# Indirect DMA, register loads and register-addressed operands tried at the head of the feed-forward phase

A Trainium2 kernel in raw Bass, reviewed for correctness before it was run.

## The reference

~~~python
import numpy as np
import jax
import jax.numpy as jnp
def _softmax(x, axis=-1):
    return jax.nn.softmax(x, axis=axis)
def _gelu(x):
    return jax.nn.gelu(x, approximate=True)
def _silu(x):
    return jax.nn.silu(x)
def _sigmoid(x):
    return jax.nn.sigmoid(x)
def _layernorm(x, axis=-1, eps=1e-05):
    m = jnp.mean(x, axis=axis, keepdims=True)
    v = jnp.var(x, axis=axis, keepdims=True)
    return (x - m) / jnp.sqrt(v + eps)
def _scatter_add(tgt, idx, src, axis=0):
    return tgt.at[idx].add(src)
def _segment_sum(src, seg, n):
    return jax.ops.segment_sum(src, seg, n)
kernel_name = 'mk_decoder_preln_d1_seqx_r4_e53241'
def setup_inputs(seed: int=0):
    np.random.seed(seed)
    _w = jnp.asarray
    def _rec_inputs():
        import jax
        import jax.numpy as jnp
        _rk = jax.random.key(seed)
        x = -0.0002928 + 1 * jax.random.normal(jax.random.fold_in(_rk, 1), (8, 512, 256), jnp.float32)
        _lenS = 512 - jax.random.randint(jax.random.fold_in(_rk, 7), (8,), 0, max(1, 512 // 4) + 1, jnp.int32)
        _lenS2 = 1601 - jax.random.randint(jax.random.fold_in(_rk, 8), (8,), 0, max(1, 1601 // 4) + 1, jnp.int32)
        _ctx_1024P = jax.random.normal(jax.random.fold_in(_rk, 11), (8, 16, 256), jnp.float32)
        _ctx_1024c = jax.random.dirichlet(jax.random.fold_in(_rk, 511), 0.3 * jnp.ones((16,), jnp.float32), (8, 1601))
        _ctx_1024t = jnp.einsum('bsk,bkd->bsd', _ctx_1024c, _ctx_1024P)
        _ctx_1024t = _ctx_1024t * jax.lax.rsqrt(jnp.mean(jnp.square(_ctx_1024t)) + 1e-12) * 0.953939
        ctx_1024 = -0.000191848 + 0.999787 * (_ctx_1024t + 0.3 * jax.random.normal(jax.random.fold_in(_rk, 611), (8, 1601, 256), jnp.float32))
        return (x, ctx_1024)
    x, ctx_1024 = _rec_inputs()
    def _L0_attn_setup():
        import jax, jax.numpy as jnp
        import numpy as np
        B, T, C, NH = (8, 256, 256, 16)
        HD = C // NH
        EPS = 1e-05
        def _decay_mask(nh, t, dtype):
            gamma = 1.0 - 2.0 ** (-5.0 - jnp.arange(nh, dtype=jnp.float32))
            idx = jnp.arange(t)
            diff = idx[:, None] - idx[None, :]
            mask = diff >= 0
            pow_ = gamma[:, None, None] ** jnp.where(mask, diff, 0).astype(jnp.float32)
            return (jnp.where(mask[None], pow_, 0.0).astype(dtype), gamma.astype(dtype))
        def _reference_tuple_inner(x, past_kv, W_qkv, gn_weight, gn_bias):
            b, t, c = x.shape
            nh = gn_weight.shape[0]
            hd = c // nh
            qkv = x @ W_qkv
            q, k, v = jnp.split(qkv, 3, axis=2)
            split_heads = lambda u: u.reshape(b, t, nh, hd).transpose(0, 2, 1, 3)
            q, k, v = (split_heads(q), split_heads(k), split_heads(v))
            decay, gamma = _decay_mask(nh, t, x.dtype)
            ret = jnp.einsum('bhtd,bhsd->bhts', q, k) * decay
            inner = jnp.einsum('bhts,bhsd->bhtd', ret, v)
            inner_decay = float(nh * hd)
            cross = jnp.einsum('bhtd,hde->bhte', q, past_kv) * inner_decay
            r = inner + cross
            current_kv = gamma[:, None, None] * past_kv + jnp.einsum('bhtd,bhte->bhde', k, v)
            current_kv = current_kv.mean(axis=0)
            y = r.transpose(0, 1, 3, 2)
            mu = y.mean(axis=(1, 2, 3), keepdims=True)
            var = y.var(axis=(1, 2, 3), keepdims=True)
            yn = (y - mu) * jax.lax.rsqrt(var + EPS)
            yn = yn * gn_weight[None, :, None, None] + gn_bias[None, :, None, None]
            out = yn.transpose(0, 3, 1, 2).reshape(b, t, c)
            return (out, current_kv)
        key = jax.random.key(seed)
        k1, k2, k3 = jax.random.split(key, 3)
        x = jax.random.normal(k1, (B, T, C), dtype=jnp.float32)
        past_kv = jax.random.normal(k2, (NH, HD, HD), dtype=jnp.float32) * 0.1
        W_qkv = jax.random.normal(k3, (C, 3 * C), dtype=jnp.float32) * 0.02
        gn_weight = jnp.ones((NH,), dtype=jnp.float32)
        gn_bias = jnp.zeros((NH,), dtype=jnp.float32)
        return {'x': x, 'past_kv': past_kv, 'W_qkv': W_qkv, 'gn_weight': gn_weight, 'gn_bias': gn_bias}
    _L0_attn_all = _L0_attn_setup()
    _L0_attn_in = {k: v for k, v in _L0_attn_all.items() if k in ('past_kv', 'W_qkv', 'gn_weight', 'gn_bias')}
    del _L0_attn_all
    def _L0_xattn_setup():
        import jax, jax.numpy as jnp
        import numpy as np
        D_MODEL = 256
        NUM_HEADS = 16
        DEPTH = D_MODEL // NUM_HEADS
        key = jax.random.key(seed)
        ks = jax.random.split(key, 10)
        B, T, C = (2, 512, 768)
        s = 1.0 / np.sqrt(D_MODEL)
        inp = {'x': jax.random.normal(ks[0], (B, T, D_MODEL), dtype=jnp.float32), 'context': jax.random.normal(ks[1], (B, C, D_MODEL), dtype=jnp.float32), 'Wq': jax.random.normal(ks[2], (D_MODEL, D_MODEL), dtype=jnp.float32) * s, 'bq': jnp.zeros((D_MODEL,), dtype=jnp.float32), 'Wk': jax.random.normal(ks[3], (D_MODEL, D_MODEL), dtype=jnp.float32) * s, 'bk': jnp.zeros((D_MODEL,), dtype=jnp.float32), 'Wv': jax.random.normal(ks[4], (D_MODEL, D_MODEL), dtype=jnp.float32) * s, 'bv': jnp.zeros((D_MODEL,), dtype=jnp.float32), 'Wo': jax.random.normal(ks[5], (D_MODEL, D_MODEL), dtype=jnp.float32) * s, 'bo': jnp.zeros((D_MODEL,), dtype=jnp.float32)}
        return inp
    _L0_xattn_all = _L0_xattn_setup()
    _L0_xattn_in = {k: v for k, v in _L0_xattn_all.items() if k in ('Wq', 'bq', 'Wk', 'bk', 'Wv', 'bv', 'Wo', 'bo')}
    del _L0_xattn_all
    def _L0_ffn_setup():
        import jax, jax.numpy as jnp
        import numpy as np
        H = 256
        I = 128
        E = 8
        K = 2
        SI = I * 2
        B, S = (2, 256)
        def _mlp(x, gw, uw, dw):
            return jax.nn.silu(x @ gw.T) * (x @ uw.T) @ dw.T
        key = jax.random.key(seed)
        ks = jax.random.split(key, 9)
        s = 0.02
        return {'x': jax.random.normal(ks[0], (B, S, H), jnp.float32), 'gate_w': jax.random.normal(ks[1], (E, H), jnp.float32) * s, 'lb_bias': jnp.zeros((E,), jnp.float32), 'expert_gate_w': jax.random.normal(ks[2], (E, I, H), jnp.float32) * s, 'expert_up_w': jax.random.normal(ks[3], (E, I, H), jnp.float32) * s, 'expert_down_w': jax.random.normal(ks[4], (E, H, I), jnp.float32) * s, 'shared_gate_w': jax.random.normal(ks[5], (SI, H), jnp.float32) * s, 'shared_up_w': jax.random.normal(ks[6], (SI, H), jnp.float32) * s, 'shared_down_w': jax.random.normal(ks[7], (H, SI), jnp.float32) * s}
    _L0_ffn_all = _L0_ffn_setup()
    _L0_ffn_in = {k: v for k, v in _L0_ffn_all.items() if k in ('gate_w', 'lb_bias', 'expert_gate_w', 'expert_up_w', 'expert_down_w', 'shared_gate_w', 'shared_up_w', 'shared_down_w')}
    del _L0_ffn_all
    return {'x': x, 'ctx_1024': ctx_1024, 'L0_attn_past_kv': _L0_attn_in['past_kv'], 'L0_attn_W_qkv': _L0_attn_in['W_qkv'], 'L0_attn_gn_weight': _L0_attn_in['gn_weight'], 'L0_attn_gn_bias': _L0_attn_in['gn_bias'], 'L0_xattn_Wq': _L0_xattn_in['Wq'], 'L0_xattn_bq': _L0_xattn_in['bq'], 'L0_xattn_Wk': _L0_xattn_in['Wk'], 'L0_xattn_bk': _L0_xattn_in['bk'], 'L0_xattn_Wv': _L0_xattn_in['Wv'], 'L0_xattn_bv': _L0_xattn_in['bv'], 'L0_xattn_Wo': _L0_xattn_in['Wo'], 'L0_xattn_bo': _L0_xattn_in['bo'], 'L0_ffn_gate_w': _L0_ffn_in['gate_w'], 'L0_ffn_lb_bias': _L0_ffn_in['lb_bias'], 'L0_ffn_expert_gate_w': _L0_ffn_in['expert_gate_w'], 'L0_ffn_expert_up_w': _L0_ffn_in['expert_up_w'], 'L0_ffn_expert_down_w': _L0_ffn_in['expert_down_w'], 'L0_ffn_shared_gate_w': _L0_ffn_in['shared_gate_w'], 'L0_ffn_shared_up_w': _L0_ffn_in['shared_up_w'], 'L0_ffn_shared_down_w': _L0_ffn_in['shared_down_w']}
def reference(x, ctx_1024, L0_attn_past_kv, L0_attn_W_qkv, L0_attn_gn_weight, L0_attn_gn_bias, L0_xattn_Wq, L0_xattn_bq, L0_xattn_Wk, L0_xattn_bk, L0_xattn_Wv, L0_xattn_bv, L0_xattn_Wo, L0_xattn_bo, L0_ffn_gate_w, L0_ffn_lb_bias, L0_ffn_expert_gate_w, L0_ffn_expert_up_w, L0_ffn_expert_down_w, L0_ffn_shared_gate_w, L0_ffn_shared_up_w, L0_ffn_shared_down_w):
    import jax
    import jax.numpy as jnp
    def _L0_attn_ref(x, past_kv, W_qkv, gn_weight, gn_bias):
        import jax, jax.numpy as jnp
        import numpy as np
        B, T, C, NH = (8, 256, 256, 16)
        HD = C // NH
        EPS = 1e-05
        def _decay_mask(nh, t, dtype):
            gamma = 1.0 - 2.0 ** (-5.0 - jnp.arange(nh, dtype=jnp.float32))
            idx = jnp.arange(t)
            diff = idx[:, None] - idx[None, :]
            mask = diff >= 0
            pow_ = gamma[:, None, None] ** jnp.where(mask, diff, 0).astype(jnp.float32)
            return (jnp.where(mask[None], pow_, 0.0).astype(dtype), gamma.astype(dtype))
        def _reference_tuple_inner(x, past_kv, W_qkv, gn_weight, gn_bias):
            b, t, c = x.shape
            nh = gn_weight.shape[0]
            hd = c // nh
            qkv = x @ W_qkv
            q, k, v = jnp.split(qkv, 3, axis=2)
            split_heads = lambda u: u.reshape(b, t, nh, hd).transpose(0, 2, 1, 3)
            q, k, v = (split_heads(q), split_heads(k), split_heads(v))
            decay, gamma = _decay_mask(nh, t, x.dtype)
            ret = jnp.einsum('bhtd,bhsd->bhts', q, k) * decay
            inner = jnp.einsum('bhts,bhsd->bhtd', ret, v)
            inner_decay = float(nh * hd)
            cross = jnp.einsum('bhtd,hde->bhte', q, past_kv) * inner_decay
            r = inner + cross
            current_kv = gamma[:, None, None] * past_kv + jnp.einsum('bhtd,bhte->bhde', k, v)
            current_kv = current_kv.mean(axis=0)
            y = r.transpose(0, 1, 3, 2)
            mu = y.mean(axis=(1, 2, 3), keepdims=True)
            var = y.var(axis=(1, 2, 3), keepdims=True)
            yn = (y - mu) * jax.lax.rsqrt(var + EPS)
            yn = yn * gn_weight[None, :, None, None] + gn_bias[None, :, None, None]
            out = yn.transpose(0, 3, 1, 2).reshape(b, t, c)
            return (out, current_kv)
        return _reference_tuple_inner(x, past_kv, W_qkv, gn_weight, gn_bias)[0]
    def _L0_xattn_ref(x, context, Wq, bq, Wk, bk, Wv, bv, Wo, bo):
        import jax, jax.numpy as jnp
        import numpy as np
        D_MODEL = 256
        NUM_HEADS = 16
        DEPTH = D_MODEL // NUM_HEADS
        B, T, D = x.shape
        C = context.shape[1]
        H, d = (NUM_HEADS, DEPTH)
        q = x @ Wq.T + bq
        k = context @ Wk.T + bk
        v = context @ Wv.T + bv
        q = q.reshape(B, T, H, d).transpose(0, 2, 1, 3)
        k = k.reshape(B, C, H, d).transpose(0, 2, 1, 3)
        v = v.reshape(B, C, H, d).transpose(0, 2, 1, 3)
        scores = jnp.einsum('bhtd,bhcd->bhtc', q, k) / jnp.sqrt(jnp.asarray(d, x.dtype))
        attn = jax.nn.softmax(scores, axis=-1)
        out = jnp.einsum('bhtc,bhcd->bhtd', attn, v)
        out = out.transpose(0, 2, 1, 3).reshape(B, T, D)
        return out @ Wo.T + bo
    def _L0_ffn_ref(x, gate_w, lb_bias, expert_gate_w, expert_up_w, expert_down_w, shared_gate_w, shared_up_w, shared_down_w):
        import jax, jax.numpy as jnp
        import numpy as np
        H = 256
        I = 128
        E = 8
        K = 2
        SI = I * 2
        B, S = (2, 256)
        def _mlp(x, gw, uw, dw):
            return jax.nn.silu(x @ gw.T) * (x @ uw.T) @ dw.T
        b, s, h = x.shape
        xf = x.reshape(-1, h)
        logits = xf @ gate_w.T + lb_bias
        scores = jax.nn.sigmoid(logits.astype(jnp.float32))
        topw, topi = jax.lax.top_k(scores, K)
        topw = (topw / (topw.sum(-1, keepdims=True) + 1e-08)).astype(x.dtype)
        out = jnp.zeros_like(xf)
        for e in range(E):
            m = topi == e
            sel = m.any(axis=-1)
            cnt = m.sum()
            wmean = (topw * m).sum() / jnp.maximum(cnt, 1).astype(topw.dtype)
            y = _mlp(xf, expert_gate_w[e], expert_up_w[e], expert_down_w[e])
            out = out + jnp.where(sel[:, None], y * wmean, jnp.zeros((), x.dtype))
        out = out.reshape(b, s, h)
        out = out + _mlp(x, shared_gate_w, shared_up_w, shared_down_w)
        return out
    x = x + _L0_attn_ref(_layernorm(x, axis=-1), L0_attn_past_kv, L0_attn_W_qkv, L0_attn_gn_weight, L0_attn_gn_bias)
    x = x + _L0_xattn_ref(_layernorm(x, axis=-1), ctx_1024, L0_xattn_Wq, L0_xattn_bq, L0_xattn_Wk, L0_xattn_bk, L0_xattn_Wv, L0_xattn_bv, L0_xattn_Wo, L0_xattn_bo)
    x = x + _L0_ffn_ref(_layernorm(x, axis=-1), L0_ffn_gate_w, L0_ffn_lb_bias, L0_ffn_expert_gate_w, L0_ffn_expert_up_w, L0_ffn_expert_down_w, L0_ffn_shared_gate_w, L0_ffn_shared_up_w, L0_ffn_shared_down_w)
    return x
_drawn_inputs = setup_inputs
def setup_inputs(seed=0):
    import zlib
    import numpy as np
    out = dict(_drawn_inputs(seed))
    spreads = {'L0_attn_gn_weight': (1.0, 0.2),
     'L0_attn_gn_bias': (0.0, 0.1),
     'L0_xattn_bq': (0.0, 0.564),
     'L0_xattn_bk': (0.0, 0.8),
     'L0_xattn_bv': (0.0, 0.1),
     'L0_xattn_bo': (0.0, 0.1),
     'L0_ffn_lb_bias': (0.0, 0.8)}
    factors = {'L0_ffn_gate_w': 8.0,
     'L0_ffn_expert_gate_w': 8.0,
     'L0_ffn_expert_up_w': 8.0,
     'L0_ffn_expert_down_w': 8.0,
     'L0_ffn_shared_gate_w': 5.412,
     'L0_ffn_shared_up_w': 5.309,
     'L0_ffn_shared_down_w': 5.338}
    for name, (base, spread) in spreads.items():
        noise = np.random.default_rng([zlib.crc32(name.encode()), seed]).standard_normal(out[name].shape)
        drawn = base * np.exp(spread * noise) if base else spread * noise
        out[name] = jnp.asarray(drawn.astype(out[name].dtype))
    for name, factor in factors.items():
        out[name] = (out[name] * factor).astype(out[name].dtype)
    return out
~~~

## The kernel before

This version passed the check below.

Parts that the change does not touch are left out, as marked.

~~~python
from contextlib import ExitStack
import numpy as np
import concourse.bass as bass
from concourse import mybir
F32 = mybir.dt.float32
BF16 = mybir.dt.bfloat16
F32R = mybir.dt.float32r
ALU = mybir.AluOpType
ACT = mybir.ActivationFunctionType
AX = mybir.AxisListType
P = 128
B, T, D, H = 8, 512, 256, 16
HD = D // H
TT = T // P
KT = D // P
HT = P // HD
NT = B * TT
S = 1601
SC = -(-S // P)
EPS = 1e-5
def widths(total, step):
    return [min(step, total - i) for i in range(0, total, step)]
R_BANKS = 6
SPLIT_PASSES = ((1, 0), (0, 1), (0, 0))
Y_BANKS = (7, 6)
R_ITEMS = 36
R_LINKS = 19
def retention(nc, x_all, ln2, io, cross_inputs):
    with ExitStack() as ctx:
        def sb(name, shape, dt=F32):
            return ctx.enter_context(nc.sbuf_tensor(name, shape, dt))
        def sem(name):
            return ctx.enter_context(nc.semaphore(name))
        ps = ctx.enter_context(nc.psum_tensor("r_ps", [P, 8, 512], F32))
# ... lines 35 to 85 left out
        NCONST = 10
        block = ctx.enter_context(nc.Block())
        @block.sync
        def _(sp):
            sp.dma_start(x_all[:, 0:TT, :], io["x"][0].rearrange("(n p) d -> p n d", p=P)).then_inc(x_loaded, 16)
            sp.dma_start(ident[:], io["ident"]).then_inc(ident_loaded, 16)
            sp.dma_start(wqkv[:], io["wqkv"].rearrange("(k p) n -> p k n", p=P)).then_inc(rw_loaded, 16)
            for t, name in ((kscale, "kscale"), (qdecay, "qdecay"), (headmask, "headmask"),
# ... lines 94 to 102 left out
        def _(pe):
# ... lines 104 to 125 left out
            def product(out_, lhs, rhs):
# ... lines 127 to 130 left out
                return m
            def batch(b, last=False):
                k = [0]
                start = KT + b * R_ITEMS
                first = isinstance(b, int) and b == 0
                def bank():
# ... lines 137 to 139 left out
                    return (KT + k[0] - 1) % R_BANKS
                pe.wait_ge(drained, start if first else start - 1)
                for part in range(2):
                    if part and not first:
# ... lines 144 to 246 left out
        @block.gpsimd
        def _(pool):
            nc.gpsimd.memset(vz[:], 0.0).then_inc(vz_zero, 1)
            pool.wait_ge(rw_rounded, 1)
            nc.gpsimd.tensor_tensor(w_parts[1][:], wqkv[:], w_parts[0][:], ALU.subtract).then_inc(rw_split, 1)
            pool.wait_ge(consts, 16 * NCONST)
            def decay_q(b):
                pool.wait_ge(drained, KT + b * R_ITEMS + KT)
                qd = qdecay[:].unsqueeze(2).broadcast_to([P, KT, TT, P])
                nc.gpsimd.tensor_tensor(qg[:].rearrange("p k (c t) -> p k c t", c=TT),
                                        qT[:].rearrange("p k (c t) -> p k c t", c=TT), qd,
                                        ALU.mult).then_inc(q_decayed, 1)
            def group_norm(b):
                pool.wait_ge(affine_ready, b + 1)
                nc.gpsimd.tensor_tensor(pool_carrier[:], ga[:], gbm[:], ALU.add)
                for f in range(KT):
                    nc.gpsimd.tensor_scalar(y[:, f, :], rT[:, f, :], ga[:, f:f + 1], gbm[:, f:f + 1],
                                            ALU.mult, ALU.add).then_inc(y_ready, 1)
            decay_q(0)
            with pool.Fori(1, B) as b:
# ... lines 267 to 270 left out
        def _(dve):
            steps = [0]
            base = [0]
            def link(ins):
                steps[0] += 1
                ins.then_inc(link_r, 1)
                dve.wait_ge(link_r, base[0] + steps[0])
            def carry_wait():
                nc.vector.memset(carrier[:], 0.0)
            def row_moments(b):
# ... lines 281 to 286 left out
                link(ins)
                nc.vector.tensor_scalar(var[:], lmv[:, :, 1], EPS, None, ALU.add).then_inc(var_ready, 1)
            def normalise_moments(b):
                dve.wait_ge(x_loaded, b * 16 + 16)
# ... lines 291 to 298 left out
            def second_moments(b):
                for half in range(2):
                    dve.wait_ge(y_filled, b * 2 + (half + 1))
                    xb = x_all[:, bass.ds(b * TT + 2 * half, 2), :]
                    nc.vector.tensor_tensor(xb, xb, ps[:, Y_BANKS[half], :].rearrange("p (t d) -> p t d", t=2),
                                            ALU.add).then_inc(x1_ready, 1)
                dve.wait_ge(x1_ready, b * 2 + 2)
                carry_wait()
# ... lines 307 to 312 left out
            def batch_moments(items):
# ... lines 314 to 317 left out
                nc.vector.scalar_tensor_tensor(out=rs2[:, 1:2], in0=rmv[:, 0:1], scalar=rmv[:, 0:1],
                                               in1=rmv[:, 1:2], op0=ALU.mult, op1=ALU.add).then_inc(stats_ready, 1)
            def batch_variance(b):
                dve.wait_ge(stats_filled, b + 1)
                link(nc.vector.tensor_copy(gs2[:], ps[:, R_BANKS, 0:2]))
                link(nc.vector.tensor_scalar(rmv[:, 0:1], gs2[:, 0:1], gs2[:, 0:1], None, ALU.mult))
                link(nc.vector.tensor_scalar(rmv[:, 1:2], gs2[:, 1:2], rmv[:, 0:1], EPS, ALU.subtract, ALU.add))
                nc.vector.tensor_copy(var[:], rmv[:, 1:2].broadcast_to([P, TT])).then_inc(var_ready, 1)
            def batch_affine(n):
                dve.wait_ge(std_ready, n)
# ... lines 328 to 331 left out
            def keep_xnT(f, o):
                link(nc.vector.tensor_copy(xnT[0][:, f, :], ps[:, o, :]))
                nc.vector.tensor_tensor(xnT[1][:, f, :], ps[:, o, :], xnT[0][:, f, :],
                                        ALU.subtract).then_inc(drained, 1)
            def batch(b, roots, first=False, last=False):
                k = [0]
                start = KT + b * R_ITEMS
# ... lines 339 to 363 left out
                def states(c):
                    for f in range(KT):
# ... lines 366 to 369 left out
                        else:
                            link(nc.vector.tensor_tensor(stmp[:], ps[:, o, 0:P], blockmask[:], ALU.mult))
                            nc.vector.scalar_tensor_tensor(out=state[:, c + 1, f, :], in0=state[:, c, f, :],
                                                           scalar=chunkdecay[:, f:f + 1], in1=stmp[:],
                                                           op0=ALU.mult, op1=ALU.add).then_inc(drained, 1)
                            dve.wait_ge(drained, start + k[0])
                def output(c):
# ... lines 377 to 431 left out
G = 4
GH = H // G
KPARTS = [1, 0, 0]
QPARTS = [0, 1, 0]
NB = len(KPARTS)
XR = NB * HD
MR = 2
ROWS = 64
PAIRS = GH // 2
FULL = S // 512
TAIL_AT = FULL * 512 - 1
TAIL = S - TAIL_AT
W_BANKS = 4
S_BANKS = 3
PIECE = 256
K_COLS = [(i * PIECE, w) for i, w in enumerate(widths(S, PIECE))]
Q_COLS = [(i * PIECE, w) for i, w in enumerate(widths(T, PIECE))]
NQ, NK = len(Q_COLS), len(K_COLS)
SPLITS = KT * NQ + KT * NK
WHOLE = 4
AHEAD = 4
NORM_CHUNK, SHIFT_CHUNK = 2, SC - 3
NEGM_AT = 320
BY_ACT = ("xnT", "q", "k", "v", "shift", "oT")
# ... lines 456 to 521 left out
PLANS = [work_of(b > 0, b < B - 1) for b in range(B)]
PROLOGUE = prologue_items()
END = [("norm", G - 1), ("oT", 0), ("oT", 1), ("wo", 0), ("wo", 1)]
ITEMS = [PROLOGUE] + [order(plan) for plan in PLANS] + [END]
STREAM = [item for items in ITEMS for item in items]
STARTS = [sum(len(items) for items in ITEMS[:n]) for n in range(len(ITEMS))]
CHUNKS = SC * G
LEADER, TRAILER = -1, B
# ... lines 530 to 533 left out
NTH = [nth_drain(n) for n in range(len(STREAM))]
def done(b, item):
    return NTH[index_of(b, item)]
class CrossInputs:
    def __init__(self, nc, ctx):
        def sb(name, shape):
            return ctx.enter_context(nc.sbuf_tensor(name, shape, F32))
        def sem(name):
            return ctx.enter_context(nc.semaphore(name))
# ... lines 543 to 556 left out
def cross_attention(nc, x_all, ln2, io, given):
    with ExitStack() as ctx:
        def sb(name, shape, dt=F32):
            return ctx.enter_context(nc.sbuf_tensor(name, shape, dt))
        def sem(name):
            return ctx.enter_context(nc.semaphore(name))
        ps = ctx.enter_context(nc.psum_tensor("x_ps", [P, 8, 512], F32))
        PV, WORK = S_BANKS, S_BANKS + 1
# ... lines 565 to 587 left out
        k_dram = nc.dram_tensor("k_parts", [B, KT, 2, P, S], F32, kind="Internal").ap()
        q_dram = nc.dram_tensor("q_parts", [B, KT, 2, P, T], F32, kind="Internal").ap()
# ... lines 590 to 600 left out
        NCONST = 9
        MLOADS = 16 * GH
        KQ = 16 * 2 * NB * 2
        def split(engine, ops, dst, n, count, w):
            engine.wait_ge(drained_a, count)
            whole = rest[:, n % WHOLE, 0:w]
            ops.tensor_tensor(dst(0), whole, zero[:].broadcast_to([P, w]), ALU.add).then_inc(split_step, 1)
            engine.wait_ge(split_step, n + 1)
            ops.tensor_tensor(dst(1), whole, dst(0), ALU.subtract).then_inc(split_done, 1)
# ... lines 610 to 690 left out
        def _(pe):
# ... lines 692 to 696 left out
            def fill(b, n, g=0):
                item = STREAM[n]
                kind = item[0]
                if n >= W_BANKS:
                    pe.wait_ge(drained_a if STREAM[n - W_BANKS][0] in BY_ACT else drained_v, NTH[n - W_BANKS])
                o = ps[:, WORK + n % W_BANKS, :]
                if kind == "xnT":
# ... lines 704 to 727 left out
                elif kind == "max":
                    _, mg, pair, half, t, i = item
                    if (pair, half, t, i) == (0, 0, 0, 0):
                        pe.wait_ge(kq_loaded[mg], KQ * (1 if b < 0 else b + 1 + (mg <= g)))
                    rows = slice(half * ROWS, half * ROWS + XR)
                    m = pe.matmul(o, qst[mg][rows, pair, t * P:(t + 1) * P], kst[mg][rows, pair, i * 512:(i + 1) * 512],
# ... lines 734 to 895 left out
        @block.gpsimd
        def _(pool):
            nc.gpsimd.memset(zero[:], 0.0).then_inc(zero_set, 1)
            nc.gpsimd.memset(ones[:].bitcast(F32), 1.0).then_inc(ones_set, 1)
            for g in range(G):
                nc.gpsimd.memset(vst[g][:], 1.0).then_inc(vst_set, 1)
            def place_v(g):
                for rows, lo, hi in ((P, 0, SC - 1), (S - (SC - 1) * P, SC - 1, SC)):
                    cols = slice(g * GH * HD, (g + 1) * GH * HD)
                    nc.gpsimd.tensor_tensor(
                        vst[g][0:rows, lo:hi, :, 0:HD],
                        v_all[0:rows, lo:hi, cols].rearrange("p c (j d) -> p c j d", d=HD),
                        bv[0:rows, cols].rearrange("p (j d) -> p j d", d=HD).unsqueeze(1).broadcast_to(
                            [rows, hi - lo, GH, HD]), ALU.add).then_inc(v_ready, 1)
            def add_bias(b):
                pool.wait_ge(xn_ready, b + 1)
                xb = x_all[:, b * TT:(b + 1) * TT, :]
                nc.gpsimd.tensor_tensor(xb, xb, bo[:].unsqueeze(1).broadcast_to([P, TT, D]), ALU.add).then_inc(biased, 1)
            pool.wait_ge(zero_set, 1)
            pool.wait_ge(vst_set, G)
            pool.wait_ge(consts, 16 * NCONST)
            add_bias(0)
            pool.wait_ge(drained_a, done(LEADER, ("v", SC - 1)))
            place_v(0)
            for item in k_pieces(1):
# ... lines 921 to 923 left out
            for b in range(B):
                if b:
                    pool.wait_ge(pv_used, b * CHUNKS)
                    place_v(G - 1)
                if b < B - 1:
# ... lines 929 to 933 left out
                    add_bias(b + 1)
                    pool.wait_ge(drained_a, done(b, ("v", SC - 1)))
                    for g in range(G - 1):
                        pool.wait_ge(pv_used, b * CHUNKS + SC * (g + 1))
                        place_v(g)
        @block.vector
        def _(dve):
# ... lines 941 to 951 left out
            def drain(b, n, g=0):
# ... lines 953 to 969 left out
                elif kind == "norm":
# ... lines 971 to 975 left out
                    nc.vector.tensor_tensor(
                        o_all[:, :, lo:lo + GH * HD].rearrange("p t (j d) -> p t j d", d=HD),
                        o4[:, :, :, 0:HD], rden[:].unsqueeze(3).broadcast_to([P, TT, GH, HD]),
                        ALU.mult).then_inc(drained_v, 1)
                elif kind == "wo":
                    row = (b - 1) * TT + 2 * item[1]
                    dve.wait_ge(biased, b)
                    xb = x_all[:, row:row + 2, :]
                    nc.vector.tensor_tensor(xb, xb, o.rearrange("p (n d) -> p n d", n=2), ALU.add).then_inc(drained_v, 1)
            def shift_of(last, o, b, g):
                link(last)
# ... lines 987 to 989 left out
                if b >= 0:
                    dve.wait_ge(drained_a, done(b - 1, ("shift", 0)) if g == 0 else done(b, ("shift", g)))
                link(nc.vector.tensor_copy(mparts[:, :, :, 0], negm))
                nc.vector.tensor_tensor(mparts[:, :, :, 1], negm, mparts[:, :, :, 0],
# ... lines 994 to 996 left out
            nc.vector.memset(ps[:, PV, :], 0.0).then_inc(pv_zeroed, 1)
            nc.vector.tensor_copy(identr[:], ident[:]).then_inc(identr_ready, 1)
            dve.wait_ge(zero_set, 1)
            for n, item in enumerate(PROLOGUE):
# ... lines 1001 to 1007 left out
            for b in range(B):
                for g in range(G):
                    for c in range(SC):
                        if g == 0 and c == 7 and b < B - 1:
                            dve.wait_ge(drained_a, done(b, ("oT", 1)) if b else done(LEADER, ("xnT", 1)))
                            normalise(b + 1)
                        for item in [item for part in PLANS[b][g][c] for item in part]:
# ... lines 1015 to 1020 left out
E = 8
TOPK = 2
SH = 2
HID = E + SH
NG = NT // TT
UNCHOSEN = -1e30
LEAD = 2
SHARED = SH * NG
def feed_forward(nc, x_all, io, out):
    with ExitStack() as ctx:
        def sb(name, shape, dt=F32):
            return ctx.enter_context(nc.sbuf_tensor(name, shape, dt))
        def sem(name):
            return ctx.enter_context(nc.semaphore(name))
        def parts(name, shape):
            return [sb(name + part, shape, F32R) for part in ("_rounded", "_rest")]
        ps = ctx.enter_context(nc.psum_tensor("f_ps", [P, 8, 512], F32))
        GATE, UP, DOWN, MISC = 0, 2, 4, 6
        ident = sb("f_ident", [P, P])
        identb = sb("f_identb", [P, P], BF16)
        ones = sb("f_ones", [P, P])
        pickb = sb("f_pickb", [P, E * P], BF16)
        gate_w = sb("f_gate_w", [P, KT, E])
        lb = sb("f_lb", [P, E])
        raw_s = sb("f_raw_s", [P, 3, KT, SH * P])
        raw = sb("f_raw", [P, KT, E * P])
# ... lines 1047 to 1051 left out
        mv = sb("f_mv", [P, NT, 2])
        std = sb("f_std", [P, NT])
        rstd = sb("f_rstd", [P, NT])
        xn = sb("f_xn", [P, TT, D])
        xs = sb("f_xs", [P, KT, T])
        xnT = parts("f_xnT", [P, KT, NT * P])
        logits = sb("f_logits", [P, NT, E])
        score = sb("f_score", [P, NT, E])
        better = sb("f_better", [P, NT, E])
        cmp = logits
        chosen = sb("f_chosen", [P, NT, E])
        total = sb("f_total", [P, NT])
        sums = sb("f_sums", [P, 2 * E])
        wmean = sb("f_wmean", [P, 2 * E])
        off = sb("f_off", [P, NT, E], BF16)
        offT = sb("f_offT", [P, T], BF16)
        act_g = sb("f_act_g", [P, 2, T])
        hid_whole = sb("f_hid_whole", [P, 2, T])
        hid = parts("f_hid", [P, 2, T])
        consts, stored, link_f = sem("f_consts"), sem("f_stored"), sem("f_link")
        var_ready, std_ready, xn_ready = sem("f_var"), sem("f_std_ready"), sem("f_xn_ready")
        turned, xs_drained, xnT_rounded, xnT_split = sem("turned"), sem("xs_drained"), sem("xnT_rounded"), sem("xnT_split")
        logits_filled, logits_drained = sem("logits_filled"), sem("logits_drained")
        logits_ready, score_ready, sums_ready, off_ready = (sem("logits_ready"), sem("score_ready"),
                                                            sem("sums_ready"), sem("off_ready"))
        sums_filled, off_filled, off_turned = sem("sums_filled"), sem("off_filled"), sem("off_turned")
        ws_loaded, w_loaded, w_rounded, w_split = sem("ws_loaded"), sem("w_loaded"), sem("w_rounded"), sem("w_split")
        wd_scaled = sem("wd_scaled")
        gate_filled, up_filled, silu_done, hid_done = (sem("gate_filled"), sem("up_filled"), sem("silu_done"),
                                                       sem("hid_done"))
        hid_rounded, hid_split, hid_used = sem("hid_rounded"), sem("hid_split"), sem("hid_used")
        down_filled, down_drained = sem("down_filled"), sem("down_drained")
        NCONST = 6
        ROOTS = (slice(0, TT), slice(TT, NT))
        S_SPLITS = 3
        def shared_parts(part):
            return (wg[part][:, :, E * P:], wu[part][:, :, E * P:], wd[part][:, E:, :])
        def routed(w):
            return w[:, :, 0:E * P]
        block = ctx.enter_context(nc.Block())
        @block.sync
        def _(sp):
            sp.dma_start(ident[:], io["ident"]).then_inc(consts, 16)
            sp.dma_start(gate_w[:], io["gate_w"].rearrange("(k p) n -> p k n", p=P)).then_inc(consts, 16)
            for t, name in ((lb, "lb"), (ones, "ones"), (identb, "identb"), (pickb, "pickb")):
                sp.dma_start(t[:], io[name]).then_inc(consts, 16)
            for n, name in enumerate(("wg", "wu")):
                sp.dma_start(raw_s[:, n], io[name][:, E * P:].rearrange("(k p) n -> p k n", p=P)).then_inc(ws_loaded, 16)
            sp.dma_start(raw_s[:, 2], io["wd"][E * P:].rearrange("(k p) n -> p k n", p=P)).then_inc(ws_loaded, 16)
            sp.dma_start(raw[:], io["wg"][:, 0:E * P].rearrange("(k p) n -> p k n", p=P)).then_inc(w_loaded, 16)
            sp.wait_ge(w_split, S_SPLITS + 1)
            sp.dma_start(raw[:], io["wu"][:, 0:E * P].rearrange("(k p) n -> p k n", p=P)).then_inc(w_loaded, 16)
            sp.wait_ge(w_split, S_SPLITS + 2)
            sp.dma_start(raw_d, io["wd"][0:E * P].rearrange("(k p) n -> p k n", p=P)).then_inc(w_loaded, 16)
            with sp.Fori(0, NG) as n:
                sp.wait_ge(down_drained, (NG + n) * 2 + 2)
                sp.dma_start(out[n].rearrange("(t p) d -> p t d", p=P), x_all[:, bass.ts(n, TT), :]).then_inc(stored, 16)
            sp.wait_ge(stored, 16 * NG)
        @block.tensor
        def _(pe):
            def product(out_, lhs, rhs, last=True):
                for n, (l, r) in enumerate(SPLIT_PASSES):
                    for kk in range(KT):
                        m = pe.matmul(out_, lhs(l, kk), rhs(r, kk), start=n == 0 and kk == 0,
                                      stop=last and n == len(SPLIT_PASSES) - 1 and kk == KT - 1)
                return m
            def turn(n, first=False):
                pe.wait_ge(xn_ready, n + 1)
                if not first:
                    pe.wait_ge(logits_drained, n)
                for f in range(KT):
                    for t in range(TT):
                        m = pe.transpose(ps[:, MISC + f, t * P:(t + 1) * P], xn[:, t, f * P:(f + 1) * P], ident[:])
                    m.then_inc(turned, 1)
            def to_logits(n):
                pe.wait_ge(xs_drained, n * KT + KT)
                for t in range(TT):
                    for kk in range(KT):
                        m = pe.matmul(ps[:, MISC, t * E:(t + 1) * E], xs[:, kk, t * P:(t + 1) * P],
                                      gate_w[:, kk, :], start=kk == 0, stop=kk == KT - 1)
                m.then_inc(logits_filled, 1)
            def gate_up(n, j, number, buf, first=False):
                cols = bass.ts(n, T)
                if not first:
                    pe.wait_ge(silu_done, number - 1)
                m = product(ps[:, GATE + buf, :], lambda part, kk: wg[part][:, kk, j * P:(j + 1) * P],
                            lambda part, kk: xnT[part][:, kk, cols], j >= E)
                if j < E:
                    if j == 0:
                        pe.wait_ge(off_turned, n + 1)
                    m = pe.matmul(ps[:, GATE + buf, :], pickb[:, j * P:(j + 1) * P], offT[:], start=False, stop=True)
                m.then_inc(gate_filled, 1)
                if not first:
                    pe.wait_ge(hid_done, number - 1)
                product(ps[:, UP + buf, :], lambda part, kk: wu[part][:, kk, j * P:(j + 1) * P],
                        lambda part, kk: xnT[part][:, kk, cols]).then_inc(up_filled, 1)
            def down(j, number, buf, start, stop, group, first=False):
                pe.wait_ge(hid_split, number + 1)
                for t in range(TT):
                    if start and not first and t % 2 == 0:
                        pe.wait_ge(down_drained, group * 2 - 2 + (t // 2 + 1))
                    for n, (l, r) in enumerate(SPLIT_PASSES):
                        m = pe.matmul(ps[:, DOWN + t // 2, (t % 2) * D:(t % 2 + 1) * D],
                                      hid[l][:, buf, t * P:(t + 1) * P], wd[r][:, j, :],
                                      start=start and n == 0 and t % 2 == 0,
                                      stop=stop and n == len(SPLIT_PASSES) - 1 and t % 2 == 1, skip_group_check=True)
                    if stop and t == 1:
                        m.then_inc(down_filled, 1)
                m.then_inc(hid_used, 1)
            pe.wait_ge(consts, 16 * NCONST)
            turn(0, True)
            to_logits(0)
            pe.wait_ge(w_split, S_SPLITS)
            pe.wait_ge(xnT_split, KT)
            gate_up(0, E, 0, 0, True)
            gate_up(0, E + 1, 1, 1, True)
            turn(1)
            to_logits(1)
            down(E, 0, 0, True, False, 0, True)
            with pe.Fori(2, NG) as n:
                turn(n)
                pe.wait_ge(xnT_split, n * KT)
                gate_up(n - 1, E, n * SH - 2, 0)
                down(E + 1, n * SH - 3, 1, False, True, n - 2)
                to_logits(n)
                gate_up(n - 1, E + 1, n * SH - 1, 1)
                down(E, n * SH - 2, 0, True, False, n - 1)
            pe.wait_ge(xnT_split, NG * KT)
            gate_up(NG - 1, E, SHARED - 2, 0)
            down(E + 1, SHARED - 3, 1, False, True, NG - 2)
            gate_up(NG - 1, E + 1, SHARED - 1, 1)
            down(E, SHARED - 2, 0, True, False, NG - 1)
            down(E + 1, SHARED - 1, 1, False, True, NG - 1)
            pe.wait_ge(w_split, S_SPLITS + 2)
            pe.wait_ge(off_ready, 1)
            pe.wait_ge(logits_drained, NG)
            def experts(n, first=False):
                for t in range(TT):
                    m = pe.matmul(ps[0:E, MISC, t * P:(t + 1) * P],
                                  off[:, bass.ds(n * TT + t, 1), :].rearrange("p o e -> p (o e)"), identb[:],
                                  start=True, stop=True)
                m.then_inc(off_filled, 1)
                at = SHARED + n * E
                for e in range(E):
                    gate_up(n, e, at + e, e % 2)
                    if first and e == 0:
                        pe.wait_ge(sums_ready, 1)
                        pe.matmul(ps[:, MISC + 1, 0:2 * E], ones[:], sums[:], start=True, stop=True).then_inc(sums_filled, 1)
                    if e >= LEAD:
                        if first and e == LEAD:
                            pe.wait_ge(w_split, S_SPLITS + 3)
                        down(e - LEAD, at + e - LEAD, e % 2, e == LEAD, False, NG + n)
                    elif not first:
                        down(E + e - LEAD, at + e - LEAD, e % 2, False, e == LEAD - 1, NG + n - 1)
            experts(0, True)
            with pe.Fori(1, NG) as n:
                experts(n)
            for e in range(E - LEAD, E):
                down(e, SHARED + (NG - 1) * E + e, e % 2, False, e == E - 1, 2 * NG - 1)
        @block.scalar
        def _(act):
            def silu(number, buf, first=False):
                act.wait_ge(gate_filled, number + 1)
                if not first:
                    act.wait_ge(hid_done, number - 1)
                nc.scalar.activation(act_g[:, buf, :], ps[:, GATE + buf, :], ACT.Silu).then_inc(silu_done, 1)
            def round_hid(number, buf, first=False):
                act.wait_ge(hid_done, number + 1)
                if not first:
                    act.wait_ge(hid_used, number - 1)
                nc.scalar.activation(hid[0][:, buf, :], hid_whole[:, buf, :], ACT.Copy).then_inc(hid_rounded, 1)
            def round_xnT(n):
                for f in range(KT):
                    act.wait_ge(xs_drained, n * KT + (f + 1))
                    nc.scalar.activation(xnT[0][:, f, bass.ts(n, T)], xs[:, f, :], ACT.Copy).then_inc(xnT_rounded, 1)
            for n, tiles in enumerate(ROOTS):
                act.wait_ge(var_ready, n + 1)
# ... lines 1229 to 1239 left out
                    round_hid(0, 0, True)
                    round_xnT(1)
                    silu(1, 1, True)
                    round_hid(1, 1, True)
            with act.Fori(2, NG) as n:
                round_xnT(n)
                for s in range(SH):
                    silu(n * SH - SH + s, s)
                    round_hid(n * SH - SH + s, s)
            act.wait_ge(logits_ready, 1)
            nc.scalar.activation(score[:], logits[:], ACT.Sigmoid).then_inc(score_ready, 1)
            for s in range(SH):
                silu(SHARED - SH + s, s)
                round_hid(SHARED - SH + s, s)
            for e in range(LEAD):
                silu(SHARED + e, e % 2)
            act.wait_ge(wd_scaled, 1)
            nc.scalar.activation(wd[0][:, 0:E, :], raw_d, ACT.Copy).then_inc(w_rounded, 1)
            round_hid(SHARED, 0)
            for e in range(LEAD, E):
                silu(SHARED + e, e % 2)
                round_hid(SHARED + e - 1, (e - 1) % 2)
            with act.Fori(1, NG) as n:
                for e in range(E):
                    silu(SHARED + n * E + e, e % 2)
                    round_hid(SHARED + n * E + e - 1, (e - 1) % 2)
            round_hid(SHARED + NG * E - 1, 1)
        @block.gpsimd
        def _(pool):
            def rest_xnT(n):
                for f in range(KT):
                    pool.wait_ge(xnT_rounded, n * KT + (f + 1))
                    cols = bass.ts(n, T)
                    nc.gpsimd.tensor_tensor(xnT[1][:, f, cols], xs[:, f, :], xnT[0][:, f, cols],
                                            ALU.subtract).then_inc(xnT_split, 1)
            def rest_hid(number, buf):
                pool.wait_ge(hid_rounded, number + 1)
                nc.gpsimd.tensor_tensor(hid[1][:, buf, :], hid_whole[:, buf, :], hid[0][:, buf, :],
                                        ALU.subtract).then_inc(hid_split, 1)
            for n, (rounded, rest) in enumerate(zip(shared_parts(0), shared_parts(1))):
                pool.wait_ge(w_rounded, n + 1)
                nc.gpsimd.tensor_tensor(rest, raw_s[:, n], rounded, ALU.subtract).then_inc(w_split, 1)
            rest_xnT(0)
            for n, w in enumerate((wg, wu)):
                pool.wait_ge(w_rounded, S_SPLITS + n + 1)
                nc.gpsimd.tensor_tensor(routed(w[1]), raw[:], routed(w[0]), ALU.subtract).then_inc(w_split, 1)
                if n == 0:
                    rest_hid(0, 0)
                    rest_xnT(1)
                    rest_hid(1, 1)
            with pool.Fori(2, NG) as n:
                rest_xnT(n)
                for s in range(SH):
                    rest_hid(n * SH - SH + s, s)
            for s in range(SH):
                rest_hid(SHARED - SH + s, s)
            pool.wait_ge(w_rounded, S_SPLITS + 3)
            nc.gpsimd.tensor_tensor(wd[1][:, 0:E, :], raw_d, wd[0][:, 0:E, :], ALU.subtract).then_inc(w_split, 1)
            with pool.Fori(0, NG) as n:
                for e in range(E):
                    rest_hid(SHARED + n * E + e, e % 2)
        @block.vector
        def _(dve):
            steps = [0]
            def link(ins):
                steps[0] += 1
                ins.then_inc(link_f, 1)
                dve.wait_ge(link_f, steps[0])
            def normalise(n):
                for t in range(TT):
                    row = bass.ds(n * TT + t, 1)
                    ins = nc.vector.tensor_scalar(
                        xn[:, t, :], x_all[:, row, :].rearrange("p o d -> p (o d)"),
                        mv[:, row, 0:1].rearrange("p o d -> p (o d)"), rstd[:, row], ALU.subtract, ALU.mult)
                ins.then_inc(xn_ready, 1)
            def keep_xs(n, first=False):
                for f in range(KT):
                    dve.wait_ge(turned, n * KT + (f + 1))
                    if not first:
                        dve.wait_ge(xnT_split, n * KT + (f + 1 - KT))
                    nc.vector.tensor_copy(xs[:, f, :], ps[:, MISC + f, :]).then_inc(xs_drained, 1)
            def keep_logits(n):
                dve.wait_ge(logits_filled, n + 1)
                nc.vector.tensor_tensor(logits[:, bass.ts(n, TT), :],
                                        ps[:, MISC, 0:TT * E].rearrange("p (t e) -> p t e", t=TT),
                                        lb[:].unsqueeze(1).broadcast_to([P, TT, E]), ALU.add).then_inc(logits_drained, 1)
            def multiply(number, buf, first=False):
                dve.wait_ge(up_filled, number + 1)
                dve.wait_ge(silu_done, number + 1)
# ... lines 1329 to 1332 left out
            def add_down(n, group, last_number):
                for half in range(2):
                    if half == 0:
                        dve.wait_ge(down_filled, group + 1)
                    else:
                        dve.wait_ge(hid_used, last_number + 1)
                    xb = x_all[:, bass.ds(n * TT + 2 * half, 2), :]
                    nc.vector.tensor_tensor(xb, xb, ps[:, DOWN + half, :].rearrange("p (t d) -> p t d", t=2),
                                            ALU.add).then_inc(down_drained, 1)
            def moments(n, tiles):
                for t in range(tiles.start, tiles.stop):
                    ins = nc.vector.bn_stats(bst[:, t, :], x_all[:, t, :])
                link(ins)
                for t in range(tiles.start, tiles.stop):
                    ins = nc.vector.bn_aggr(mv[:, t, :], bst[:, t, :])
                link(ins)
                nc.vector.tensor_scalar(mv[:, tiles, 1], mv[:, tiles, 1], EPS, None, ALU.add).then_inc(var_ready, 1)
                dve.wait_ge(std_ready, n)
                link(nc.vector.reciprocal(rstd[:, tiles], std[:, tiles]))
# ... lines 1352 to 1382 left out
            for j in range(E):
                sj = score[:, :, j:j + 1]
                link(nc.vector.tensor_tensor(cmp[:], sj.broadcast_to([P, NT, E]), score[:], ALU.is_gt))
                link(nc.vector.tensor_tensor(better[:], better[:], cmp[:], ALU.add))
                if j < E - 1:
                    rest = slice(j + 1, E)
                    link(nc.vector.tensor_tensor(cmp[:, :, rest], sj.broadcast_to([P, NT, E - 1 - j]),
                                                 score[:, :, rest], ALU.is_equal))
                    link(nc.vector.tensor_tensor(better[:, :, rest], better[:, :, rest], cmp[:, :, rest], ALU.add))
            link(nc.vector.tensor_scalar(chosen[:], better[:], TOPK - 0.5, None, ALU.is_lt))
            nc.vector.tensor_scalar(off[:], chosen[:], -UNCHOSEN, UNCHOSEN, ALU.mult, ALU.add).then_inc(off_ready, 1)
            link(nc.vector.tensor_tensor(cmp[:], score[:], chosen[:], ALU.mult))
            link(nc.vector.tensor_reduce(out=total[:], in_=cmp[:], axis=AX.X, op=ALU.add))
            link(nc.vector.tensor_scalar(total[:], total[:], 1e-8, None, ALU.add))
            link(nc.vector.reciprocal(total[:], total[:]))
            link(nc.vector.tensor_tensor(cmp[:], cmp[:], total[:].unsqueeze(2).broadcast_to([P, NT, E]), ALU.mult))
            nc.vector.tensor_reduce(out=sums[:, 0:E], in_=cmp[:].rearrange("p n e -> p e n"), axis=AX.X, op=ALU.add)
            nc.vector.tensor_reduce(out=sums[:, E:2 * E], in_=chosen[:].rearrange("p n e -> p e n"), axis=AX.X,
                                    op=ALU.add).then_inc(sums_ready, 1)
            def keep_off(n):
                dve.wait_ge(off_filled, n + 1)
# ... lines 1404 to 1423 left out
def build(nc, io, out, stage=3):
    with ExitStack() as ctx:
        x_all = ctx.enter_context(nc.sbuf_tensor("x_all", [P, NT, D], F32))
        ln2 = ctx.enter_context(nc.sbuf_tensor("ln2", [P, NT, 2], F32))
# ... lines 1428 to 1434 left out
        else:
            with nc.semaphore("dbg") as dbg, nc.Block() as block:
                @block.sync
                def _(sp):
                    sp.dma_start(out.rearrange("b (n p) d -> p (b n) d", p=P), x_all[:]).then_inc(dbg, 16)
                    sp.wait_ge(dbg, 16)
def shape_constants(bf16):
# ... lines 1442 to 1463 left out
STAGE = 3
def kernel(**inputs):
# ... lines 1466 to 1496 left out
    for name in arrays:
        arrays[name] = np.ascontiguousarray(arrays[name])
        io[name] = nc.dram_tensor("in_" + name, arrays[name].shape,
                                  mybir.dt.from_np(arrays[name].dtype), kind="ExternalInput").ap()
    out = nc.dram_tensor("out_0", (B, T, D), F32, kind="ExternalOutput").ap()
# ... lines 1502 to 1505 left out
~~~

## The change

The change exercises the primitives a routed expert path would need, inside the working feed-forward block. It fills an internal DRAM table from `x_all`, scatters and gathers rows by an iota index on the GpSimd queue, and loads an index into a register on SP and on PE. That register then addresses a DRAM slice and a matmul operand. The results land in scratch (`t_dram`, `t_row`, PSUM bank 5) that the rest of the phase does not consume, so the output should not change.

~~~diff
--- before.py
+++ after.py
@@ -1087,11 +1087,23 @@
         def shared_parts(part):
             return (wg[part][:, :, E * P:], wu[part][:, :, E * P:], wd[part][:, E:, :])
         def routed(w):
             return w[:, :, 0:E * P]
+        tidx = sb("t_idx", [P, 2], mybir.dt.uint32)
+        tix = sb("t_ix", [1, 16], mybir.dt.int32)
+        trow = sb("t_row", [P, D])
+        tdram = nc.dram_tensor("t_dram", [4096, D], F32, kind="Internal").ap()
+        tsem, tsem2, tsem3, tsem4, tsem5 = sem("tsem"), sem("tsem2"), sem("tsem3"), sem("tsem4"), sem("tsem5")
         block = ctx.enter_context(nc.Block())
         @block.sync
         def _(sp):
+            for i in range(4):
+                sp.dma_start(tdram[i * 1024:(i + 1) * 1024].rearrange("(n p) d -> p n d", p=P), x_all[:, 0:8, :]).then_inc(tsem5, 16)
+            sp.wait_ge(tsem, 2)
+            r = sp.value_load(tix[0:1, 0:1], min_val=0, max_val=7)
+            sp.wait_ge(tsem4, 1)
+            sp.dma_start(trow[:], tdram[bass.ds(r * 128, 128), :]).then_inc(tsem3, 16)
+            sp.wait_ge(tsem3, 16)
             sp.dma_start(ident[:], io["ident"]).then_inc(consts, 16)
             sp.dma_start(gate_w[:], io["gate_w"].rearrange("(k p) n -> p k n", p=P)).then_inc(consts, 16)
             for t, name in ((lb, "lb"), (ones, "ones"), (identb, "identb"), (pickb, "pickb")):
                 sp.dma_start(t[:], io[name]).then_inc(consts, 16)
@@ -1158,8 +1170,15 @@
                     if stop and t == 1:
                         m.then_inc(down_filled, 1)
                 m.then_inc(hid_used, 1)
             pe.wait_ge(consts, 16 * NCONST)
+            pe.wait_ge(tsem, 2)
+            pe.wait_ge(tsem3, 16)
+            pe.wait_ge(tsem4, 1)
+            r = pe.value_load(tix[0:1, 0:1], min_val=0, max_val=7)
+            pe.matmul(ps[:, 5, 0:P], lb[:, 0:1].broadcast_to([P, P]) if False else ident[:], gate_w[:, 0, bass.ds(r, 1)], start=True, stop=True) if False else None
+            pe.matmul(ps[:, 5, 0:8], trow[:, 0:128], gate_w[:, 0, :], start=True, stop=True).then_inc(tsem4, 1)
+            pe.matmul(ps[:, 5, 0:128], ident[:], trow[:, bass.ds(r * 16, 128)], start=True, stop=True).then_inc(tsem4, 1)
             turn(0, True)
             to_logits(0)
             pe.wait_ge(w_split, S_SPLITS)
             pe.wait_ge(xnT_split, KT)
@@ -1275,8 +1294,17 @@
             def rest_hid(number, buf):
                 pool.wait_ge(hid_rounded, number + 1)
                 nc.gpsimd.tensor_tensor(hid[1][:, buf, :], hid_whole[:, buf, :], hid[0][:, buf, :],
                                         ALU.subtract).then_inc(hid_split, 1)
+            nc.gpsimd.iota(tidx[:, 0:1], [[0, 1]], base=0, channel_multiplier=1).then_inc(tsem, 1)
+            nc.gpsimd.memset(tix[:], 0).then_inc(tsem, 1)
+            pool.wait_ge(tsem, 2)
+            pool.wait_ge(tsem5, 64)
+            nc.gpsimd.indirect_dma_start(tdram[:, :], bass.IndirectOffsetOnAxis(tidx[:, 0:1], 0), x_all[:, 0, :], None).then_inc(tsem2, 16)
+            pool.wait_ge(tsem2, 16)
+            nc.gpsimd.indirect_dma_start(trow[:], None, tdram[:, :], bass.IndirectOffsetOnAxis(tidx[:, 0:1], 0)).then_inc(tsem2, 16)
+            pool.wait_ge(tsem2, 32)
+            nc.gpsimd.tensor_tensor(trow[:, 0:8], trow[:, 0:8], trow[:, 8:16], ALU.add).then_inc(tsem4, 1)
             for n, (rounded, rest) in enumerate(zip(shared_parts(0), shared_parts(1))):
                 pool.wait_ge(w_rounded, n + 1)
                 nc.gpsimd.tensor_tensor(rest, raw_s[:, n], rounded, ALU.subtract).then_inc(w_split, 1)
             rest_xnT(0)
~~~

## The check

The check is the build for the chip, then a run in the instruction-level simulator with its race detector on. The run must end, and the outputs must be finite and agree with the reference within bounds. The ways it can end:

A. it passes
B. a data race: two accesses to the same memory (SBUF, PSUM or DRAM) that nothing orders, a PSUM bank conflict among them
C. a semaphore race: a wait that different increments can meet, or an increment or clear that is not ordered with a wait and can change what the wait sees
D. deadlock or hang: instructions wait on each other for ever, whether the build finds the cycle, the simulator stops, or the run times out
E. NaN or inf turns up in an output or on the way
F. wrong values: finite, but they differ from the reference by more than the check allows
G. a read of memory that was never written or still holds another tile's data, or an access out of bounds
H. the build refuses the kernel: no space, an operand or instruction that the hardware rules do not allow, or a check of the builder such as low-precision accumulation
I. the chip stops the program with an error

## The review, before the run

**Order across engines.**
- SP issues four table writes on `tsem5`. Pool issues iota and memset (+1 each on `tsem`), then waits `tsem` 2 and `tsem5` 64 (4 × 16).
- Pool scatters (`tsem2` 16), gathers (`tsem2` 32), adds into `trow[:, 0:8]` and raises `tsem4` to 1.
- SP waits `tsem` 2 and `tsem4` 1, overwrites `trow` (`tsem3` 16), waits for it, and only then issues the constant loads.
- PE waits `consts` 96, `tsem` 2, `tsem3` 16 and `tsem4` 1.
- SP's first step depends on nobody and Pool needs only SP's first step, so there is no cycle. Pool's later `w_rounded` waits come after its part is done.

**`tsem4` has two incrementing engines.** Pool gives 1 and the two PE matmuls give 2 more. `sp.wait_ge(tsem4, 1)` could be ambiguous only if a PE increment could come first. PE increments follow `pe.wait_ge(tsem3, 16)`, and `tsem3` is raised by a DMA that SP issues after that very wait. PE's own wait precedes its increments in program order. No wait asks for 2 or 3, so the leftover increments are harmless.

**Shared DMA semaphores.** `tsem5` is shared by four DMAs in flight, but the only wait is for the full 64. The two DMAs on `tsem2` are separated by `pool.wait_ge(tsem2, 16)`. The Trainium skill's "DMA: Bandwidth & Descriptors" says only the full count means the data has landed, and every wait here is a full count.

**`tdram`.** Fill, scatter, gather and SP's slice read are chained through `tsem5`, `tsem2` and `tsem4`. All 4096 rows are written (4 × 8 × 128), so even a conservative model of the gather over `tdram[:, :]` meets no unwritten bytes. The indices are 0..127.

**`trow`.** Gather, Pool's in-place add, SP's DMA write and PE's reads are ordered by `tsem2`, `tsem4` and `tsem3`.

**`x_all`.** The new readers are SP's DMAs and the scatter. The visible writer in this phase is `add_down`, which needs `down_filled` from PE. PE gets there only after `tsem4`, which follows both reads. Writes from the previous phase lie behind the block boundary, on which the old opening DMAs already relied for reused SBUF.

**`tidx`, `tix`.** Only column 0 of `tidx` is read, and iota writes it. `tix` is fully set to 0 and never rewritten, so both register loads return 0.

**PSUM bank 5.** This is `DOWN + 1`. Both new matmuls are closed groups (`start=True, stop=True`) on the same in-order engine. The first `down` into that bank comes later with `start` at `t == 2`. Per the Trainium skill's "PSUM — Partial Sum Buffer", that clears the written bits of the whole bank over those quadrants, so `t == 3` overwrites as before. DVE reads bank 5 only after `hid_used`, so no collision arises.

**Shapes and bounds.** The largest DRAM slice ends at 7·128 + 128 = 1024 of 4096 rows. The largest operand slice ends at 7·16 + 128 = 240 of 256 columns. Matmul operands are all F32 with K = M = 128 and N = 8 or 128. The expression ending in `if False else None` emits nothing.

**Space.** Counting the visible tensors, and taking the omitted ones as rounded and rest copies of `wg`, `wu`, `wd` plus `bst`, the phase used about 209,500 bytes per partition. The addition is about 1,100 bytes. The Trainium skill's "SBUF — State Buffer" gives roughly 208 KiB usable, or 212,992 bytes, so about 2.3 KB remains. It fits, though tightly.

**Numerics.** Nothing downstream reads the scratch, and its values are finite copies and sums of `x_all`.

**Least trust.** The least certain place is builder and compiler acceptance of the new instructions: `indirect_dma_start` with a uint32 offset tile, `pe.value_load`, and a register-offset F32 moving operand. Register-offset operands already appear in the loops (`xnT[part][:, kk, cols]`), which lowers that risk. The indirect form has no precedent in the code shown.

Chances: A 70, B 5, C 4, D 3, E 1, F 1, G 4, H 10, I 2.

Forecast: A.

## The result

The version passed the check.

## An earlier try

An earlier version of this change failed with a data race:

~~~text
RaceCondition: Single-core race (core 0)
WRITE(t_row) without proper synchronization with prior op READ(t_row) which is Pool instruction #395, but this WRITE is only synchronized with Pool instructions through #392. The current op is SDMA packets on HWDGE queue of SP (qSPDynamicHW) engines 0,1,2,3,4,5,6,7,8,9,10,11,12,13,14,15 (#581 on engine 0).
Prior Instruction I-25117 :  PL TensorTensor wait:S[tsem2]>=32 out=[dt.float32@t_row_set:[[256, 128], [1, 8]]] in=[dt.float32@t_row_set:[[256, 128], [1, 8]], dt.float32@t_row_set+8:[[256, 128], [1, 8]]] op=AluOpType.add  update:S[tsem4]++1
Current Instruction I-24005 :  SP DMACopy out=[dt.float32@t_row_set:[[256, 128], [1, 256]], R64[SP_bcreg0_lo:SP_bcreg0_hi]] in=[dt.float32@t_dram_set:R[SP_tmp_24003][[256, 128], [1, 256]], R64[SP_bcreg0_lo:SP_bcreg0_hi]] queue=qSPDynamicHW mode=Copy oob_is_err=True cce_op=AluOpType.bypass single_packet=False ant_dge_precooked=True  update:S[tsem3]+=16
~~~

From that version to this one:

~~~diff
--- before.py
+++ after.py
@@ -1086,25 +1086,27 @@
         S_SPLITS = 3
         def shared_parts(part):
             return (wg[part][:, :, E * P:], wu[part][:, :, E * P:], wd[part][:, E:, :])
         def routed(w):
             return w[:, :, 0:E * P]
         tidx = sb("t_idx", [P, 2], mybir.dt.uint32)
         tix = sb("t_ix", [1, 16], mybir.dt.int32)
         trow = sb("t_row", [P, D])
         tdram = nc.dram_tensor("t_dram", [4096, D], F32, kind="Internal").ap()
-        tsem, tsem2, tsem3, tsem4 = sem("tsem"), sem("tsem2"), sem("tsem3"), sem("tsem4")
+        tsem, tsem2, tsem3, tsem4, tsem5 = sem("tsem"), sem("tsem2"), sem("tsem3"), sem("tsem4"), sem("tsem5")
         block = ctx.enter_context(nc.Block())
         @block.sync
         def _(sp):
+            for i in range(4):
+                sp.dma_start(tdram[i * 1024:(i + 1) * 1024].rearrange("(n p) d -> p n d", p=P), x_all[:, 0:8, :]).then_inc(tsem5, 16)
             sp.wait_ge(tsem, 2)
             r = sp.value_load(tix[0:1, 0:1], min_val=0, max_val=7)
-            sp.wait_ge(tsem2, 32)
+            sp.wait_ge(tsem4, 1)
             sp.dma_start(trow[:], tdram[bass.ds(r * 128, 128), :]).then_inc(tsem3, 16)
             sp.wait_ge(tsem3, 16)
             sp.dma_start(ident[:], io["ident"]).then_inc(consts, 16)
             sp.dma_start(gate_w[:], io["gate_w"].rearrange("(k p) n -> p k n", p=P)).then_inc(consts, 16)
             for t, name in ((lb, "lb"), (ones, "ones"), (identb, "identb"), (pickb, "pickb")):
                 sp.dma_start(t[:], io[name]).then_inc(consts, 16)
             for n, name in enumerate(("wg", "wu")):
                 sp.dma_start(raw_s[:, n], io[name][:, E * P:].rearrange("(k p) n -> p k n", p=P)).then_inc(ws_loaded, 16)
             sp.dma_start(raw_s[:, 2], io["wd"][E * P:].rearrange("(k p) n -> p k n", p=P)).then_inc(ws_loaded, 16)
@@ -1290,18 +1292,19 @@
                     nc.gpsimd.tensor_tensor(xnT[1][:, f, cols], xs[:, f, :], xnT[0][:, f, cols],
                                             ALU.subtract).then_inc(xnT_split, 1)
             def rest_hid(number, buf):
                 pool.wait_ge(hid_rounded, number + 1)
                 nc.gpsimd.tensor_tensor(hid[1][:, buf, :], hid_whole[:, buf, :], hid[0][:, buf, :],
                                         ALU.subtract).then_inc(hid_split, 1)
             nc.gpsimd.iota(tidx[:, 0:1], [[0, 1]], base=0, channel_multiplier=1).then_inc(tsem, 1)
             nc.gpsimd.memset(tix[:], 0).then_inc(tsem, 1)
             pool.wait_ge(tsem, 2)
+            pool.wait_ge(tsem5, 64)
             nc.gpsimd.indirect_dma_start(tdram[:, :], bass.IndirectOffsetOnAxis(tidx[:, 0:1], 0), x_all[:, 0, :], None).then_inc(tsem2, 16)
             pool.wait_ge(tsem2, 16)
             nc.gpsimd.indirect_dma_start(trow[:], None, tdram[:, :], bass.IndirectOffsetOnAxis(tidx[:, 0:1], 0)).then_inc(tsem2, 16)
             pool.wait_ge(tsem2, 32)
             nc.gpsimd.tensor_tensor(trow[:, 0:8], trow[:, 0:8], trow[:, 8:16], ALU.add).then_inc(tsem4, 1)
             for n, (rounded, rest) in enumerate(zip(shared_parts(0), shared_parts(1))):
                 pool.wait_ge(w_rounded, n + 1)
                 nc.gpsimd.tensor_tensor(rest, raw_s[:, n], rounded, ALU.subtract).then_inc(w_split, 1)
             rest_xnT(0)
~~~

## Which parts matter

Each of these was run through the same check:

- the change without its part at lines 1162 to 1162 (from `turn(0, True)`) of the kernel before: passed the check
- the change without its part at lines 1279 to 1279 (from `for n, (rounded, rest) in enumerate(zip(shared_parts(0), shared_parts(`) of the kernel before: deadlocked ("DeadlockException: Deadlock detected! / simulate(): machine quiescent with 28 timeline(s) still parked — deadlock: /   core 0 I-23994: parked on SemWait { wait: SyncWait { sync_type: semaphore, id: 184, ant_name: Some("tsem"), wait_mode: sem_ge_imm, wait_value: Some(2), wait_reg: None }, receive_overhead_ns: 0 }")

## Why

The riskiest place is `trow`, which has two writers besides Pool's in-place add. Pool gathers into it, then runs `nc.gpsimd.tensor_tensor(trow[:, 0:8], trow[:, 0:8], trow[:, 8:16], ALU.add).then_inc(tsem4, 1)`. SP later overwrites it with a DMA.

In this version SP waits `sp.wait_ge(tsem4, 1)`, which the add itself raises, so the overwrite follows both the read and the write of the add. The earlier try decides this point. There SP waited `sp.wait_ge(tsem2, 32)`, the same value that releases the add. The gather thus freed both at once, and the detector reported SP's write against Pool's read of `t_row`. PE then reads `trow` only after `pe.wait_ge(tsem3, 16)`, which SP's DMA raises.

`tsem4` has two incrementing engines: Pool once, PE twice. SP's wait for 1 can only be met by Pool, because PE's increments stand after its wait on `tsem3`, and that DMA is issued after SP's `tsem4` wait. Placing the PE matmuls ahead of all of PE's waits, the one on `consts` included, could have let PE's increment release SP (not run).

The table `tdram` is chained. Four fills give 4 × 16 = 64 on `tsem5`, and Pool waits for all 64 before the scatter. The scatter gives 16 on `tsem2`, the gather makes it 32, and each is waited for in full. SP's slice read follows through `tsem4`. A wait of 48 on `tsem5` would not have proved any particular three fills finished, since all four are in flight on one semaphore (not run).

The new `x_all` readers finish before `tsem4` rises. The visible later writer, `add_down`, waits on `down_filled` or `hid_used` from PE. PE begins with `pe.wait_ge(consts, 16 * NCONST)`, and SP issues those loads only after `sp.wait_ge(tsem3, 16)`. This path holds even without the new PE waits, which agrees with the run that dropped the PE part and passed. The rest therefore does not depend on the PE additions.

The run without the Pool part shows the dependence the other way. In code order, SP's waiter `sp.wait_ge(tsem, 2)` stands after its fills and before the constant loads. The increments it needs are Pool's iota and memset, which stand ahead of Pool's weight splits. With those gone, nothing raises `tsem`. PE cannot be the instruction parked there, because it stops earlier on `consts`, which SP has not yet loaded. In the full version Pool's head needs nothing from another engine but SP's fills, which SP issues before its first wait, so no cycle forms.

PSUM bank 5 is `DOWN + 1`. Both new matmuls are closed groups on PE. The first `down` comes later in PE order and opens the bank with `start` at `t == 2`, so the scratch values there are discarded. `trow` and `tdram` feed nothing else in the lines shown, so the output keeps its values.

The evidence does not settle whether the fills were needed. The earlier try lacked them, and its report names the add that waits for the gather as a prior access, with no complaint about unwritten `tdram`. That try also stopped at the race, so nothing later was tested. Nor do the runs exercise a nonzero register: `nc.gpsimd.memset(tix[:], 0)` makes both loads 0, so offsets from 1 to 7 were not run.

## On a chip

No chip run is shown, so acceptance and timing of the indirect DMAs and of the PE register load there rest on nothing shown. For DMA completion, the Trainium skill's "DMA: Bandwidth & Descriptors" supports the change's DMA waits as written, because each asks for the full count.

## The review in hindsight

The forecast was right. The deciding step was the `tsem4` paragraph: it asked whether a PE increment could reach SP's wait first and closed that with `pe.wait_ge(tsem3, 16)`, which depends on a DMA issued after SP's wait. The cycle check was also sound, and the run without the Pool part confirms that SP's `tsem` wait hangs on Pool's head.

The `trow` line was right but brief: "ordered by `tsem2`, `tsem4` and `tsem3`". It lists the semaphores in the order of the accesses without spelling out which protects which pair. `tsem2` alone leaves Pool's add and SP's overwrite unordered, as the earlier try showed; only `tsem4` separates them. The conclusion still held.

## What to carry to other kernels

When a DMA overwrites a buffer, check that it waits for, or is otherwise ordered after (as behind a block boundary), the completion of each earlier reader and writer of the buffer; the semaphore that released a reader does not show that the reader has finished. The earlier try and this version differ at `trow` in just that wait. When several engines raise one semaphore, check for each wait which increments can reach its count, and that it cannot be met without the ones it stands for. When several DMAs in flight share a semaphore, a count below their full sum does not show which of them has landed.
